# A change to a kernel

A Trainium2 kernel in raw Bass. Each change is traced through the code before it is run; then its result is given, and at the end why.

## The inputs

The reference program's inputs, by name, type and shape:

~~~text
L0_attn_x: float32 [2, 1024, 256]
L0_attn_W_key: float32 [64, 256]
L0_attn_W_value: float32 [64, 256]
L0_attn_W_output: float32 [256, 64]
L0_attn_W_shift: float32 [256, 256]
L0_attn_gate: float32 [256]
L0_attn_time_decay: float32 [64]
L0_attn_time_first: float32 [64]
L0_attn_ln_gamma: float32 [256]
L0_attn_ln_beta: float32 [256]
L0_ffn_W0: float32 [1024, 256]
L0_ffn_bias0: float32 [1024]
L0_ffn_W1: float32 [256, 1024]
L0_ffn_bias1: float32 [256]
L1_attn_Wq: float32 [256, 256]
L1_attn_bq: float32 [256]
L1_attn_Wk: float32 [256, 256]
L1_attn_bk: float32 [256]
L1_attn_Wv: float32 [256, 256]
L1_attn_bv: float32 [256]
L1_attn_Wo: float32 [256, 256]
L1_attn_bo: float32 [256]
L1_ffn_gate_w: float32 [8, 256]
L1_ffn_expert_fc1: float32 [8, 176, 256]
L1_ffn_expert_fc2: float32 [8, 176, 256]
L1_ffn_expert_proj: float32 [8, 256, 176]
L1_ffn_shared_fc1: float32 [704, 256]
L1_ffn_shared_fc2: float32 [704, 256]
L1_ffn_shared_proj: float32 [256, 704]
L1_ffn_shared_gate_w: float32 [1, 256]
~~~

## The kernel

This version passes the check below. Parts that the changes do not touch are left out, as marked.

~~~python
from contextlib import ExitStack
import math
import numpy as np
import concourse.bass as bass
from concourse import mybir
F32, F16 = mybir.dt.float32, mybir.dt.float16
ALU, ACT, AX = mybir.AluOpType, mybir.ActivationFunctionType, mybir.AxisListType
P = 128
B, T, D = 2, 1024, 256
KD = D // P
GT = 4
GW = GT * P
NG = B * T // GW
FF = 1024
FC = FF // P
NST = 64
NE, FE, FS = 8, 176, 704
FM = NE * FE + FS
MC = -(-FM // P)
ML = FM - (MC - 1) * P
NR = NE + 1
# ... lines 22 to 32 stand in the diff
WS = 2.0 ** 8
US = 2.0 ** 4
CS = 2.0 ** 8
SEL = US / (WS * CS)
# ... lines 37 to 45 left out
O_PR = O_F2 + KD * FM
O_AQ = O_PR + MC * D
O_AK = O_AQ + KD * D
O_AV = O_AK + KD * D
O_AO = O_AV + KD * D
# ... lines 51 to 57 stand in the diff
S_B0, S_LW, S_U, S_BQ, S_BK = 0, FC, FC + 1, FC + 2, FC + 4
SCOLS = FC + 6
R_B1, R_G, R_GAM, R_BET, R_BV, R_BO = range(6)
def block_kernel(nc, x_in, w_in, small_in, rows_in, ident_in, sel_in, order_in, masks_in, alibi_in, out):
    ctx = ExitStack()
    with ctx:
        def sb(name, shape, dt):
            return ctx.enter_context(nc.sbuf_tensor(name, shape, dt))
        def sem(name):
            return ctx.enter_context(nc.semaphore(name))
        shared = sb("shared", [P, SHARED // 4], F32)
        def part_of_shared():
            at = [0]
            def part(name, shape, dt):
# ... lines 72 to 74 left out
                assert at[0] <= SHARED, (name, at[0])
# ... lines 76 to 82 left out
        wkv_part, moe_part, att_part = part_of_shared(), part_of_shared(), part_of_shared()
# ... lines 84 to 91 left out
        ve = sb("ve", [P, GT], F32)
        rstd = sb("rstd", [P, GT], F32)
# ... lines 94 to 98 left out
        small = sb("small", [P, SCOLS], F32)
        rows = sb("rows", [P, 6, D], F32)
        ident = sb("ident", [P, P], F16)
# ... lines 102 to 104 left out
        hT = sb("hT", [P, FC, GW], F16)
# ... lines 106 to 129 left out
        zh = wkv_part("zh", [P, GT, D], F16)
        zl = wkv_part("zl", [P, GT, D], F16)
        zTh = wkv_part("zTh", [P, KD, GW], F16)
        zTl = wkv_part("zTl", [P, KD, GW], F16)
        ka = wkv_part("ka", [NST, GW], F32)
        ev = wkv_part("ev", [NST, GW], F32)
        zve = sb("zve", [P, GT], F32)
        zrstd = sb("zrstd", [P, GT], F32)
        kb = wkv_part("kb", [NST, GW], F32)
        wkv = wkv_part("wkv", [NST, GW], F32)
        decay = sb("decay", [NST, 1], F32)
        decayw = wkv_part("decayw", [NST, GW], F32)
        nu = sb("nu", [NST, 1], F32)
# ... lines 143 to 163 stand in the diff
        low_banks = [ctx.enter_context(nc.psum_tensor(f"bank{i}", [P, 512], F32)) for i in range(2)]
        mid = ctx.enter_context(nc.psum_tensor("mid", [P, 4, 512], F32))
        bank = [low_banks[0][:], low_banks[1][:]] + [mid[:, i, :] for i in range(4)]
        ybank = ctx.enter_context(nc.psum_tensor("ybank", [P, 2, 512], F32))
        tp = bank[0].bitcast(F16).rearrange("p (k c) -> p k c", k=KD)
        order4 = order[:].unsqueeze(1).to_broadcast([P, GT, NE])
        tp2 = bank[1].bitcast(F16).rearrange("p (k c) -> p k c", k=KD)
# ... lines 171 to 177 left out
        x_done = sem("x_done")
# ... lines 179 to 181 left out
        ve_done = sem("ve_done")
        rstd_done = sem("rstd_done")
# ... lines 184 to 238 left out
        p32_done = sem("p32_done")
        ph_done = sem("ph_done")
        pl_done = sem("pl_done")
# ... lines 242 to 251 stand in the diff
        mt_ready = sem("mt_ready")
        mT_done = sem("mT_done")
        st_ready = sem("st_ready")
        exp_done = sem("exp_done")
        pv_done = sem("pv_done")
# ... lines 257 to 259 left out
        att_done = sem("att_done")
        ah_done = sem("ah_done")
        al_done = sem("al_done")
        ath_ready = sem("ath_ready")
        atl_ready = sem("atl_ready")
# ... lines 265 to 273 stand in the diff
        def tiles(g, t=0, n=GT):
            return bass.ds(g * GT + t, n)
        def W(parts, col, n, rows_=P):
            return parts[0:rows_, col:col + n]
        def row(i, n):
            return rows[:, i:i + 1, :].to_broadcast([P, n, D])
        def pe_transpose_high(pe, n):
            pe.wait_ge(nh_done, n + 1)
            for t in range(GT):
                for k in range(KD):
                    last = nc.tensor.transpose(tp[:, k, t * P:(t + 1) * P], nh[:, t, k * P:(k + 1) * P], ident[:])
            last.then_inc(th_ready, 1)
        def pe_transpose_low(pe, n, ns):
            pe.wait_ge(nl_done, ns + 1)
            pe.wait_ge(xTh_done, n + 1)
            for t in range(GT):
                for k in range(KD):
                    last = nc.tensor.transpose(tp[:, k, t * P:(t + 1) * P], nl[:, t, k * P:(k + 1) * P], ident[:])
# ... lines 292 to 306 left out
        def pe_ffn(pe, n, f, g, steps):
# ... lines 308 to 315 left out
            def project(c):
                pe.wait_ge(gelu_done, FC * f + c + 1)
                if c == 0:
                    pe.wait_ge(x_done, n + 1)
# ... lines 320 to 336 left out
        def pe_moe(pe, n, ns, m, g, steps):
# ... lines 338 to 351 left out
            def project(c):
                rows_ = P if c < MC - 1 else ML
                pe.wait_ge(ul_done, MC * m + c + 1)
                if c == 0:
                    pe.wait_ge(x_done, n + 1)
# ... lines 357 to 375 left out
        def pe_wkv(pe, n, ns, q, b):
            pe.wait_ge(xTh_done, n + 2)
            pe.wait_ge(xTl_done, ns + 2)
            for j in range(2):
                if j == 0:
                    pe.wait_ge(x_done, n + 1)
# ... lines 382 to 410 left out
            for j in range(2):
                pe.wait_ge(stl_done, q + j + 1)
                if j == 1:
                    pe.wait_ge(x_done, n + 2)
# ... lines 415 to 420 left out
        def act_round(act, n):
# ... lines 422 to 424 left out
            nc.scalar.copy(nh[:], n32[:]).then_inc(nh_done, 1)
        def act_high_out(act, n, g):
            act.wait_ge(th_ready, n + 1)
            nc.scalar.copy(xTh[:, :, tokens(g)], tp).then_inc(xTh_done, 1)
# ... lines 429 to 431 left out
        def act_routes_out(act, m):
            act.wait_ge(ct_ready, m + 1)
            nc.scalar.copy(cT[:], tp[0:2 * NR, 0, :]).then_inc(cT_done, 1)
        def act_weights(act, r):
            for j in range(RING):
                act.wait_ge(w_in_done[j], 16 * (r + 1))
                nc.scalar.activation(wh[:, bass.ds((RING * r + j) * WCH, WCH)], stage[:, j, :], ACT.Copy,
                                     scale=WS).then_inc(w_high, 1)
        def act_ffn(act, f, steps):
            for c in range(FC):
                act.wait_ge(h_ready, FC * f + c + 1)
                nc.scalar.activation(hT[:, c, :], bank[2 + c % 4], ACT.Gelu, bias=small[:, S_B0 + c:S_B0 + c + 1],
                                     scale=1 / WS).then_inc(gelu_done, 1)
                for step in steps.get(c, ()):
                    step(act)
        def act_moe(act, m, steps):
            for c in range(MC):
                rows_ = P if c < MC - 1 else ML
                act.wait_ge(h1_ready, MC * m + c + 1)
                nc.scalar.activation(sg[0:rows_, c % 2, :], bank[2 + c % 2][0:rows_, :], ACT.Silu,
                                     scale=1 / WS).then_inc(silu_done, 1)
                act.wait_ge(u32_done, MC * m + c + 1)
                nc.scalar.copy(uh[0:rows_, c % 2, :], u32[0:rows_, c % 2, :]).then_inc(uh_done, 1)
                for step in steps.get(c, ()):
                    step(act)
        def act_wkv(act, q):
            for j in range(2):
# ... lines 459 to 461 left out
                nc.scalar.copy(zh[:], zn[:]).then_inc(zh_done, 1)
# ... lines 463 to 465 left out
                nc.scalar.copy(zTh[:], tp2).then_inc(zTh_done, 1)
            for j in range(2):
                act.wait_ge(kv_ready, q + j + 1)
                nc.scalar.activation(ka[:], bank[2 + j][0:NST, :], ACT.Exp, scale=-1 / WS).then_inc(ek_done, 1)
# ... lines 470 to 472 left out
                nc.scalar.copy(sth[:, j, :], st32[:, j, :]).then_inc(sth_done, 1)
# ... lines 474 to 476 left out
        def dve_moments(dve, n, g, first=False):
            dve.wait_ge(x_done, 1 if first else n - 2)
# ... lines 479 to 482 left out
            dve.sem_inc(wait_carrier, 1)
# ... lines 484 to 487 left out
            nc.vector.tensor_scalar(ve[:], mv[:, :, 1], EPS, None, ALU.add).then_inc(ve_done, 1)
        def dve_scale(dve, n, g):
            dve.wait_ge(rstd_done, n + 1)
# ... lines 491 to 504 left out
        def dve_skip(dve, n, j):
            dve.wait_ge(n32_done, n + 1)
            nc.vector.tensor_tensor(R[:, j, :, :], n32[:], omg[:].unsqueeze(1).to_broadcast([P, GT, D]),
                                    ALU.mult).then_inc(R_done, 1)
        def dve_routes(dve, m):
# ... lines 510 to 539 left out
            nc.vector.tensor_tensor(s1[:], s1[:], s2[:], ALU.add).then_inc(rt_sel, 1)
            nc.vector.tensor_scalar(comb[:, :, NE:NR], er[:, :, NE:NR], 1.0, None, ALU.add).then_inc(rt_sel, 1)
# ... lines 542 to 545 left out
            nc.vector.tensor_scalar(comb[:, :, NE:NR], er[:, :, NE:NR], CS, None, ALU.mult).then_inc(comb_done, 1)
# ... lines 547 to 558 left out
        def dve_ffn_sum(dve, n, f, g):
            dve.wait_ge(y_ready, n + 1)
            for h in range(2):
                nc.vector.scalar_tensor_tensor(t16[:, h, :].rearrange("p (t d) -> p t d", t=2),
                                               ybank[:, h, :].rearrange("p (t d) -> p t d", t=2), 1 / WS,
                                               row(R_B1, 2), ALU.mult, ALU.add).then_inc(t16_done, 1)
# ... lines 565 to 569 left out
            last.then_inc(x_done, 1)
        def dve_sum(dve, n, g, factor):
# ... lines 572 to 576 left out
            last.then_inc(x_done, 1)
        def dve_moe(dve, m, steps):
            for c in range(MC):
# ... lines 580 to 582 left out
                nc.vector.tensor_tensor(pr[0:rows_, c % 2, :], bank[4 + c % 2][0:rows_, :], sg[0:rows_, c % 2, :],
                                        ALU.mult).then_inc(pr_done, 1)
                dve.wait_ge(pr_done, MC * m + c + 1)
                nc.vector.tensor_tensor(u32[0:rows_, c % 2, :], bank[1][0:rows_, :], pr[0:rows_, c % 2, :],
                                        ALU.mult).then_inc(u32_done, 1)
                for step in steps.get(c, ()):
                    step(dve)
        def dve_wkv(dve, n, q, b):
            for j in range(2):
# ... lines 592 to 598 left out
                nc.vector.tensor_tensor(z[:], z[:], R[:, j, :, :], ALU.add).then_inc(wk_step, 1)
# ... lines 600 to 604 left out
                dve.sem_inc(wait_carrier, 1)
# ... lines 606 to 609 left out
                nc.vector.tensor_scalar(zve[:], mv[:, :, 1], EPS, None, ALU.add).then_inc(zve_done, 1)
# ... lines 611 to 630 left out
            for j in range(2):
                dve.wait_ge(ek_done, q + j + 1)
                nc.vector.tensor_scalar(kb[:], ka[:], 1.0, None, ALU.add).then_inc(wk2_step, 1)
# ... lines 634 to 636 left out
                nc.vector.scalar_tensor_tensor(wkv[:], bank[4 + j][0:NST, :], 1 / WS, ev[:], ALU.mult,
                                               ALU.mult).then_inc(wk2_step, 1)
                dve.wait_ge(wk2_step, 2 * (q + j) + 2)
                nc.vector.tensor_tensor_scan(st32[:, j, :], decayw[:], wkv[:],
                                             0.0 if j == 0 else st32[:, 0, GW - 1:GW], ALU.mult,
                                             ALU.add).then_inc(st_done, 1)
                dve.wait_ge(sth_done, q + j + 1)
                nc.vector.tensor_tensor(stl[:, j, :], st32[:, j, :], sth[:, j, :], ALU.subtract).then_inc(stl_done, 1)
            for j in range(2):
                dve_sum(dve, n + j, 2 * b + j, 1 / WS)
        def pool_root(pool, n, src, dst, src_done, dst_done):
            pool.wait_ge(src_done, n + 1)
            nc.gpsimd.tensor_tensor(dst[:], src[:], mhalf[:], ALU.pow).then_inc(dst_done, 1)
        def pool_moe(pool, m, steps):
            for c in range(MC):
                rows_ = P if c < MC - 1 else ML
                pool.wait_ge(uh_done, MC * m + c + 1)
                nc.gpsimd.tensor_tensor(ul[0:rows_, c % 2, :], u32[0:rows_, c % 2, :], uh[0:rows_, c % 2, :],
                                        ALU.subtract).then_inc(ul_done, 1)
                for step in steps.get(c, ()):
# ... lines 657 to 667 stand in the diff
        def pe_qkv(pe, n, ns, a, g):
            pe.wait_ge(xTh_done, n + 1)
            pe.wait_ge(xTl_done, ns + 1)
            for i, off in enumerate((O_AQ, O_AK)):
                for m in range(KD):
# ... lines 673 to 675 left out
                    for k in range(KD):
                        for j, (ws, xs) in enumerate(((wh, xTh), (wh, xTl), (wl, xTh))):
                            last = nc.tensor.matmul(bank[2 + o % 2], W(ws, off + k * D + m * P, P),
# ... lines 679 to 682 left out
            pe.wait_ge(v_done, a + 1)
            for t in range(GT):
                for j, (xs, ws) in enumerate(((xTh, wh), (xTh, wl), (xTl, wh))):
                    for k in range(KD):
                        last = nc.tensor.matmul(ybank[:, t // 2, (t % 2) * D:(t % 2 + 1) * D], xs[:, k, tokens(g, t, P)],
# ... lines 688 to 690 left out
        def act_qkv(act, a):
            for o in range(4):
                act.wait_ge(qk_ready, 4 * a + o + 1)
                act.wait_ge(pl_done, 4 * a + o + 1)
                q = o < 2
                m = o % 2
                nc.scalar.activation(p32[:, o % 2, :], bank[2 + o % 2], ACT.Identity,
# ... lines 698 to 779 stand in the diff
                                        skip_group_check=True)
            last.then_inc(st_ready, 1)
        def act_exp(act, u, s):
            c0 = span(s)
            act.wait_ge(pv_done, NS * u + s + 1)
            for j in range(QH):
                e = QH * s + j
                act.wait_ge(st_ready, QH * NS * u + e + 1)
                nc.scalar.activation(prob_t[:, s % 2, j, c0:512], bank[e % 2][:, c0:512], ACT.Exp,
                                     scale=1 / SS).then_inc(exp_done, 1)
        def pe_values(pe, u, par, s):
            qc, kt = STEPS[s]
            c0 = span(s)
# ... lines 793 to 799 stand in the diff
        def act_out(act, u, i):
            act.wait_ge(pv_done, NS * u + (HALF, NS)[i] + 2)
            nc.scalar.copy(o32, ybank[:, 0, :]).then_inc(o32_done, 1)
        def pe_out(pe, u, i):
            pe.wait_ge(o32_done, 2 * u + i + 1)
            for t in range(GT):
                last = nc.tensor.transpose(ybank[:, 1, t * P:(t + 1) * P], o32[:, t * P:(t + 1) * P], ident32[:])
            last.then_inc(ot_ready, 1)
        def dve_out(dve, u, i):
            dve.wait_ge(ot_ready, 2 * u + i + 1)
            ot = ybank[:, 1, :].rearrange("p (t j c) -> p t j c", t=GT, j=QH)
            nc.vector.reciprocal(rec[:], ot[:, :, :, DH]).then_inc(rec_done, 1)
            dve.wait_ge(rec_done, 2 * u + i + 1)
            dst = att[:, bass.ds(u * TT + (QC - 1 - i) * GT, GT), :].rearrange("p t (j c) -> p t j c", j=QH)
# ... lines 814 to 855 stand in the diff
            for t in range(GT):
                for k in range(KD):
                    last = nc.tensor.transpose(tp[:, k, t * P:(t + 1) * P], nh[:, t, k * P:(k + 1) * P], ident[:])
# ... lines 859 to 861 left out
            for t in range(GT):
                for k in range(KD):
                    last = nc.tensor.transpose(tp[:, k, t * P:(t + 1) * P], nl[:, t, k * P:(k + 1) * P], ident[:])
            last.then_inc(atl_ready, 1)
            pe.wait_ge(aTl_done, a + 1)
            pe.wait_ge(x_done, n + 1)
            for t in range(GT):
                for j, (xs, ws) in enumerate(((xTh, wh), (xTh, wl), (xTl, wh))):
                    for k in range(KD):
                        last = nc.tensor.matmul(ybank[:, t // 2, (t % 2) * D:(t % 2 + 1) * D], xs[:, k, tokens(g, t, P)],
# ... lines 872 to 874 left out
        def att_rows(b, j):
            return att[:, bass.ds(b * (H // QH) * TT, H // QH * TT), :].rearrange(
                "p (q t) c -> p t q c", t=TT)[:, j * GT:(j + 1) * GT, :, :]
        def quads(v):
# ... lines 879 to 885 stand in the diff
            act.wait_ge(ath_ready, a + 1)
            nc.scalar.copy(xTh[:, :, tokens(2 * b + j)], tp).then_inc(aTh_done, 1)
        def dve_att_project(dve, n, a, b, j):
# ... lines 889 to 893 left out
            for h in range(2):
                last = nc.vector.scalar_tensor_tensor(n32[:, 2 * h:2 * h + 2, :],
                                                      ybank[:, h, :].rearrange("p (t d) -> p t d", t=2), 1 / WS,
                                                      row(R_BO, 2), ALU.mult, ALU.add)
# ... lines 898 to 900 left out
            nc.vector.tensor_tensor(xs, xs, n32[:], ALU.add).then_inc(x_done, 1)
# ... lines 902 to 917 left out
        def pool_next(n):
            return {0: lambda e: pool_root(e, n, ve, rstd, ve_done, rstd_done)}
# ... lines 920 to 922 left out
        def _(sp):
            sp.dma_start(small[:], small_in).then_inc(const_done, 16)
            sp.dma_start(rows[:], rows_in).then_inc(const_done, 16)
            sp.dma_start(ident[:], ident_in).then_inc(const_done, 16)
# ... lines 927 to 930 left out
            sp.dma_start(masks[:], masks_in).then_inc(const_done, 16)
            with sp.Fori(1, NWG) as r:
                for j in range(RING):
# ... lines 934 to 958 stand in the diff
                             x[:, g * GT:(g + 1) * GT, :]).then_inc(out_done, 16)
            sp.wait_ge(out_done, 16 * NG)
        @block.gpsimd
        def _(pool):
            nc.gpsimd.memset(mhalf[:], -0.5).then_inc(pool_set, 1)
            pool.wait_ge(pool_set, 1)
            with pool.Fori(0, 5) as n:
                pool_root(pool, n, ve, rstd, ve_done, rstd_done)
            with pool.Fori(0, B) as b:
                pool_root(pool, 5 + 2 * b, ve, rstd, ve_done, rstd_done)
                for j in range(2):
                    pool_root(pool, 2 * b + j, zve, zrstd, zve_done, zrstd_done)
                pool_root(pool, 6 + 2 * b, ve, rstd, ve_done, rstd_done)
            with pool.Fori(9, 13) as n:
                pool_root(pool, n, ve, rstd, ve_done, rstd_done)
# ... lines 974 to 981 stand in the diff
        @block.tensor
        def _(pe):
            pe.wait_ge(const_done, 6 * 16)
            pe.sem_inc(pv_done, 2)
            pe_transpose_high(pe, 0)
            pe.wait_ge(w_low, 3)
            with pe.Fori(0, NG - 1) as g:
                pe_ffn(pe, g, g, g, {4: [lambda e: pe_transpose_high(e, g + 1)]})
            pe_ffn(pe, 3, 3, 3, {4: [lambda e: pe_transpose_high(e, 4)], 6: [lambda e: pe_transpose_low(e, 4, 0)]})
            with pe.Fori(0, B) as b:
# ... lines 992 to 1002 left out
            def pe_moe_layer(n0, m0, last):
# ... lines 1004 to 1006 left out
                with pe.Fori(0, NG - 1) as g:
# ... lines 1008 to 1012 left out
            pe_moe_layer(12, 0, merged(*[moe_prepare(pe_next(16 + k, SPLIT[16] + k), at)
                                         for k, at in enumerate(LAST_AT)]))
            pe.wait_ge(xTl_done, SPLIT[16] + 3)
            pe_transpose_high(pe, 19)
            pe_transpose_low(pe, 19, SPLIT[16] + 3)
            pe.wait_ge(x_done, 17)
# ... lines 1019 to 1030 stand in the diff
            pe_unit(pe, NQ - 2, 0, NQ // 2 - 1)
            pe_unit(pe, NQ - 1, 1, NQ // 2 - 1, nxt=False)
            with pe.Fori(0, NG) as g:
                pe_att_project(pe, 16 + g, g, g)
# ... lines 1035 to 1038 left out
        def _(act):
            for g in range(NG):
                act.dma_start(x[:, g * GT:(g + 1) * GT, :],
                              x_in[g * GW:(g + 1) * GW, :].rearrange("(t p) d -> p t d", p=P)).then_inc(x_in_done, 16)
            act.sem_inc(exp_done, 2)
            act_weights(act, 0)
            act.wait_ge(const_done, 6 * 16)
            nc.scalar.activation(eg[:], rows[:, R_G, :], ACT.Exp, scale=-1.0).then_inc(act_set, 1)
            nc.scalar.activation(decay[:], small[0:NST, S_LW:S_LW + 1], ACT.Exp).then_inc(act_set, 1)
            nc.scalar.activation(nu[:], small[0:NST, S_U:S_U + 1], ACT.Exp).then_inc(act_set, 1)
            nc.scalar.activation(bq4[:], small[:, S_BQ:S_BQ + KD], ACT.Copy, scale=SS / math.sqrt(DH)).then_inc(act_set, 1)
            nc.scalar.copy(ident32[:], ident[:]).then_inc(act_set, 1)
# ... lines 1051 to 1066 left out
            with act.Fori(0, NG - 1) as g:
# ... lines 1068 to 1071 left out
            def act_moe_layer(n0, m0, last):
                act_exp_routes(act, m0)
                act_routes_out(act, m0)
                with act.Fori(0, NG - 1) as g:
# ... lines 1076 to 1078 left out
                         MC - 1: [lambda e: act_routes_out(e, m0 + g + 1)]}))
                act_moe(act, m0 + NG - 1, last)
            act_moe_layer(12, 0, merged(*[moe_prepare(act_next(16 + k, k), at) for k, at in enumerate(LAST_AT)]))
            act_round(act, 19)
# ... lines 1083 to 1089 stand in the diff
            act_unit(act, NQ - 2, 0)
            act_unit(act, NQ - 1, 1, nxt=False)
            with act.Fori(0, B) as b:
                for j in range(2):
# ... lines 1094 to 1098 left out
        def _(dve):
            nc.vector.memset(decayw[:], 1.0).then_inc(set_done, 1)
            dve.wait_ge(x_in_done, 16 * NG)
            dve.sem_inc(x_done, 1)
            dve.sem_inc(mx_done, 2)
# ... lines 1104 to 1109 stand in the diff
            nc.vector.tensor_scalar(gsc[:], eg[:], 1.0, None, ALU.add).then_inc(set_done, 1)
            dve.wait_ge(set_done, 2)
            nc.vector.tensor_scalar(decayw[:], decayw[:], decay[:], None, ALU.mult).then_inc(set_done, 1)
            nc.vector.tensor_scalar(nu[:], nu[:], -1.0, None, ALU.mult).then_inc(set_done, 1)
            nc.vector.reciprocal(gsc[:], gsc[:]).then_inc(set_done, 1)
            dve.wait_ge(set_done, 5)
            nc.vector.tensor_scalar(omg[:], gsc[:], -1.0, 1.0, ALU.mult, ALU.add).then_inc(set_done, 1)
            dve.wait_ge(set_done, 6)
            nc.vector.tensor_scalar(gsc[:], gsc[:], 1 / WS, None, ALU.mult).then_inc(set_done, 1)
            dve.wait_ge(set_done, 7)
            dve_weights(dve, 1)
            with dve.Fori(0, NG - 1) as g:
# ... lines 1122 to 1139 left out
            with dve.Fori(0, NG - 1) as g:
# ... lines 1141 to 1146 left out
            def dve_moe_layer(n0, m0, last):
                s0 = SPLIT[n0]
                dve_routes(dve, m0)
                with dve.Fori(0, NG - 1) as g:
                    dve_moe(dve, m0 + g, merged(
                        moe_prepare(dve_next(n0 + g + 1, s0 + g + 1, g + 1), 1),
                        {8: [lambda e: dve_routes(e, m0 + g + 1)]}))
                    dve_sum(dve, n0 + g, g, 0.5 / (WS * US))
                dve_moe(dve, m0 + NG - 1, last)
# ... lines 1156 to 1170 stand in the diff
            dve_unit(dve, NQ - 2)
            dve_unit(dve, NQ - 1, nxt=False)
            with dve.Fori(0, B) as b:
                for j in range(2):
                    dve_att_project(dve, 16 + 2 * b + j, 2 * b + j, b, j)
            dve_normalise(dve, 20, 0)
            dve_low(dve, 20, SPLIT[20])
            dve_low_out(dve, SPLIT[20], 0)
            dve_moe_layer(20, NG, {})
# ... lines 1180 to 1185 stand in the diff
    proj[0:NE * FE] = i["L1_ffn_expert_proj"].transpose(0, 2, 1).reshape(NE * FE, D)
    proj[NE * FE:FM] = i["L1_ffn_shared_proj"].T
    w = np.zeros((P, WCOLS), np.float32)
    for at, part in ((O_W0, cols(i["L0_ffn_W0"].T, KD)), (O_W1, cols(i["L0_ffn_W1"].T, FC)),
                     (O_SH, cols(i["L0_attn_W_shift"].T, KD)), (O_WK, cols(i["L0_attn_W_key"].T, KD)),
# ... lines 1191 to 1197 stand in the diff
    small = np.zeros((P, SCOLS), np.float32)
# ... lines 1199 to 1206 stand in the diff
    ident = np.eye(P, dtype=np.float16)
    sel = np.zeros((2 * NR, MC * P), np.float16)
    for j in range(FM):
        e = min(j // FE, NE)
        sel[e, j] = sel[NR + e, j] = SEL
    order = np.broadcast_to(np.arange(NE, 0, -1, dtype=np.float32), (P, NE))
    upper = np.triu(np.full((P, P), MASK, np.float16), 1)
    masks = np.stack([upper, upper.T], 1)
    slopes = np.array([2.0 ** (-0.5 * (h + 1)) for h in range(H)], np.float32)
    scaled = np.tile(slopes, B).astype(np.float64) * SS
# ... lines 1217 to 1228 stand in the diff
    import concourse.bacc as bacc
    from concourse.bass_utils import run_bass_kernel_spmd
    nc = bacc.Bacc("TRN2", target_bir_lowering=False, num_devices=1)
    arrays = {f"in_{k}": np.ascontiguousarray(v) for k, v in packed(inputs).items()}
    args = [nc.dram_tensor(k, a.shape, mybir.dt.from_np(a.dtype), kind="ExternalInput").ap() for k, a in arrays.items()]
    out = nc.dram_tensor("out_x", (B * T, D), F32, kind="ExternalOutput").ap()
    block_kernel(nc, *args, out)
    r = run_bass_kernel_spmd(nc, [arrays], core_ids=[0])
    return r.results[0]["out_x"].reshape(B, T, D)
~~~

## The check

Each version is built for the chip and then run in the instruction-level simulator with its race detector on. The run must end, and the outputs must be finite and agree with the reference within bounds. A version can fail by a data race, a semaphore race, a deadlock, NaN or inf, wrong values, a read of memory that it has not written, or a refusal by the build. The simulator fills memory that was never written with NaN and refuses most reads of bytes that still belong to an earlier tile.

## Change 1, to the kernel above

~~~diff
--- before.py
+++ after.py
@@ -22,11 +22,13 @@
 H = 16
 DH = D // H
 TT = T // P
+HH = H // 2
 QH = 4
 NQ = B * H // QH
 VW = DH + 1
 KR = 4 + 3 * DH
 QC = T // 512
+MU = QH * TT
 SS = 16.0
 MASK = -60000.0
 EPS = 1e-5
@@ -51,7 +53,7 @@
 WCOLS = O_AO + KD * D
 WCH = 1000
 RING = 4
-SHARED = 48 * 1024
+SHARED = 49 * 1024
 NCHUNK = WCOLS // WCH
 NWG = NCHUNK // RING
 assert WCOLS % WCH == 0 and NCHUNK % RING == 0
@@ -143,21 +145,21 @@
         st32 = wkv_part("st32", [NST, 2, GW], F32)
         sth = wkv_part("sth", [NST, 2, GW], F16)
         stl = wkv_part("stl", [NST, 2, GW], F16)
-        qop = att_part("qop", [P, 2, QH, T], F16)
-        kop = att_part("kop", [P, 2, QH, T], F16)
+        qop = att_part("qop", [P, QC, QH * 512], F16).rearrange("p q (j c) -> p q j c", j=QH)
+        kop = att_part("kop", [P, QC, QH * 512], F16).rearrange("p q (j c) -> p q j c", j=QH)
+        vals = att_part("vals", [P, B * 2 * TT * HH * VW], F32)
+        vals_by = vals.rearrange("p (m t h c) -> p m t h c", m=B * 2, t=TT, h=HH)
         prob_t = att_part("prob_t", [P, 2, QH * 512], F32).rearrange("p a (j c) -> p a j c", j=QH)
         rest = prob_t.rearrange("p a j c -> p (a j c)")
         p32 = rest[:, 0:2 * GW].rearrange("p (a c) -> p a c", a=2)
         psplit = rest[:, 2 * GW:4 * GW].bitcast(F16).rearrange("p (a h c) -> p a h c", a=2, h=2)
-        vst = hT[:].rearrange("p a b -> p (a b)").bitcast(F32)[:, 0:GT * H * VW].rearrange(
-            "p (t h c) -> p t h c", t=GT, h=H)
-        vq = hT[:].rearrange("p a b -> p (a b)").bitcast(F32)[:, 0:2 * TT * QH * VW].rearrange(
-            "p (a r) -> p a r", a=2)
         att = stage_raw[:].rearrange("p (t d) -> p t d", d=QH * DH)
         o32 = t16[:].rearrange("p a b -> p (a b)").bitcast(F32)
-        mxs = sb("mxs", [P, QH * TT], F32)
-        mneg = sb("mneg", [P, QH * TT], F16)
-        mT = sb("mT", [QH * TT, 2, P], F16)
+        mxs = sb("mxs", [P, MU], F32)
+        mneg = sb("mneg", [P, QC, MU // QC], F16)
+        vq = hT[:, 1:1 + 2 * TT * QH * VW * 2 // GW + 1, :].rearrange("p a b -> p (a b)").bitcast(F32)[
+            :, 0:2 * TT * QH * VW].rearrange("p (a t r) -> p a t r", a=2, t=TT)
+        mT = hT[0:MU // QC, 0, :].rearrange("p (a h c) -> p a h c", a=2, h=QC)
         masks = sb("masks", [P, 2, P], F16)
         rec = sb("rec", [P, GT, QH], F32)
         bq4 = sb("bq4", [P, KD], F32)
@@ -242,10 +244,13 @@
         v_ready = sem("v_ready")
         v_done = sem("v_done")
         scratch_done = [sem(f"scratch_done{i}") for i in range(2)]
-        vscratch_done = sem("vscratch_done")
-        ones_in = sem("ones_in")
+        pos_done = sem("pos_done")
+        ones_done = sem("ones_done")
+        vones_done = sem("vones_done")
+        vq_done = sem("vq_done")
         op_in = [sem(f"op_in{i}") for i in range(2)]
-        m_in = [sem(f"m_in{i}") for i in range(2)]
+        ql_in = [sem(f"ql_in{i}") for i in range(2)]
+        m_in = [[sem(f"m_in{i}{h}") for h in range(QC)] for i in range(2)]
         s_ready = sem("s_ready")
         mx_done = sem("mx_done")
         mneg_done = sem("mneg_done")
@@ -265,9 +270,7 @@
         aTh_done = sem("aTh_done")
         aTl_done = sem("aTl_done")
         ob_done = sem("ob_done")
-        qs_dram = nc.dram_tensor("scratch_q", [2, B * D, T], F16).ap()
-        ks_dram = nc.dram_tensor("scratch_k", [2, B * D, T], F16).ap()
-        vs_dram = nc.dram_tensor("scratch_v", [NQ, T, QH * VW], F32).ap()
+        op_dram = nc.dram_tensor("scratch_operands", [2, B * 2, KR * HH, T], F16).ap()
         RT_STEPS = 16
         def tokens(g, t=0, n=GW):
             return bass.ds(g * GW + t * P, n)
@@ -657,11 +660,13 @@
                     step(pool)
         STEPS = [(qc, kt) for qc in reversed(range(QC)) for kt in range(4 * (qc + 1))]
         NS = len(STEPS)
-        MU = QH * TT
-        SLOTS = QH * (NS - 3)
-        M_AT = [round(MU * min(1.0, e / SLOTS)) for e in range(QH * NS + 1)]
+        HEAVY = MU // QC
+        M_SLOTS = {}
+        for v in range(MU):
+            slot = 2 + 28 * v // HEAVY if v < HEAVY else 31 + 17 * (v - HEAVY) // HEAVY
+            M_SLOTS.setdefault(slot, []).append(v)
+        M_OUT = sum(len(vs) for slot, vs in M_SLOTS.items() if slot < QH * (4 * QC + 2))
         HALF = 4 * QC
-        IN_DMAS = 9
         def span(s):
             qc, kt = STEPS[s]
             return max(0, kt * P - qc * 512)
@@ -698,82 +703,93 @@
                                      bias=bq4[:, m:m + 1] if q else small[:, S_BK + m:S_BK + m + 1],
                                      scale=SS / math.sqrt(DH) / WS if q else 1 / WS).then_inc(p32_done, 1)
                 act.wait_ge(p32_done, 4 * a + o + 1)
-                act.wait_ge(scratch_done[o % 2], 32 * (2 * a + o // 2 + 1))
+                act.wait_ge(scratch_done[o % 2], 48 * (2 * a + o // 2 + 1))
                 nc.scalar.copy(psplit[:, o % 2, 0, :], p32[:, o % 2, :]).then_inc(ph_done, 1)
-        def dve_qkv(dve, a):
+        def dve_qkv(dve, a, b, j):
             for o in range(4):
                 dve.wait_ge(ph_done, 4 * a + o + 1)
                 nc.vector.tensor_tensor(psplit[:, o % 2, 1, :], p32[:, o % 2, :], psplit[:, o % 2, 0, :],
                                         ALU.subtract).then_inc(pl_done, 1)
             dve.wait_ge(v_ready, a + 1)
-            dve.wait_ge(vscratch_done, 64 * (a + 1))
-            for t in range(GT):
-                last = nc.vector.scalar_tensor_tensor(
-                    vst[:, t, :, 0:DH], ybank[:, t // 2, (t % 2) * D:(t % 2 + 1) * D].rearrange("p (h c) -> p h c", h=H),
-                    1 / WS, rows[:, R_BV, :].rearrange("p (h c) -> p h c", h=H), ALU.mult, ALU.add)
+            for t in range(GT):
+                for m in range(2):
+                    last = nc.vector.scalar_tensor_tensor(
+                        vals_by[:, bass.ds(2 * b + m, 1), j * GT + t, :, 0:DH].rearrange("p m h c -> p (m h) c"),
+                        ybank[:, t // 2, (t % 2) * D + m * P:(t % 2) * D + (m + 1) * P].rearrange(
+                            "p (h c) -> p h c", h=HH), 1 / WS,
+                        rows[:, R_BV, m * P:(m + 1) * P].rearrange("p (h c) -> p h c", h=HH), ALU.mult, ALU.add)
             last.then_inc(v_done, 1)
+        PLACES = (((0, 2), (1,)), ((0, 1), (2,)))
         def sp_qkv(sp, a, b, j):
             for o in range(4):
-                dst = qs_dram if o < 2 else ks_dram
                 for part, done in ((0, ph_done), (1, pl_done)):
                     sp.wait_ge(done, 4 * a + o + 1 + 2 * part)
-                    sp.dma_start(dst[part, bass.ds(b * D + (o % 2) * P, P), j * GW:(j + 1) * GW],
-                                 psplit[:, o % 2, part, :]).then_inc(scratch_done[o % 2], 16)
-            sp.wait_ge(v_done, a + 2)
-            for quad in range(H // QH):
-                dst = vs_dram[bass.ds(b * (H // QH) + quad, 1), j * GW:(j + 1) * GW, :]
-                sp.dma_start(dst.rearrange("u (t p) c -> p (u t) c", p=P),
-                             vst[:, :, quad * QH:(quad + 1) * QH, :].rearrange("p t h c -> p t (h c)")
-                             ).then_inc(vscratch_done, 16)
-        def sp_operands(sp, u, par):
-            for c, (op, src, parts) in enumerate(((qop, qs_dram, (0, 1, 0)), (kop, ks_dram, (0, 0, 1)))):
-                sp.dma_start(op[0:4, par, :, :], alibi_in[c, 0:4, bass.ds(u * QH, QH), :]).then_inc(op_in[par], 16)
-                for i, part in enumerate(parts):
-                    sp.dma_start(op[4 + i * DH:4 + (i + 1) * DH, par, :, :],
-                                 src[part, bass.ds(u * QH * DH, QH * DH), :].rearrange("(j d) n -> d j n", d=DH)
-                                 ).then_inc(op_in[par], 16)
-            sp.dma_start(vq[:, par, :].rearrange("p (t c) -> p t c", t=TT),
-                         vs_dram[bass.ds(u, 1), :, :].rearrange("u (t p) c -> p (u t) c", p=P)).then_inc(op_in[par], 16)
+                    for place in PLACES[o // 2][part]:
+                        row0 = (4 + place * DH) * HH
+                        dst = op_dram[o // 2, bass.ds(2 * b + o % 2, 1), row0:row0 + P, j * GW:(j + 1) * GW]
+                        sp.dma_start(dst.rearrange("m r n -> r (m n)"),
+                                     psplit[:, o % 2, part, :]).then_inc(scratch_done[o % 2], 16)
+        def sp_load(sp, i, par, c, q, done):
+            op = (qop, kop)[c]
+            src = op_dram[c, bass.ds(i, 1), :, q * 512:(q + 1) * 512].rearrange("m (r h) n -> r (m h) n", h=HH)
+            sp.dma_start(op[64 * par:64 * par + KR, q, :, :], src[:, par * QH:(par + 1) * QH, :]).then_inc(done, 16)
+        def sp_load_upper(sp, i, par):
+            sp_load(sp, i, par, 1, 1, op_in[par])
+            sp_load(sp, i, par, 0, 1, op_in[par])
+        def sp_load_lower(sp, i, par):
+            sp_load(sp, i, par, 1, 0, op_in[par])
+            sp_load(sp, i, par, 0, 0, ql_in[par])
+        def block_of(v):
+            return v % HEAVY // GT, GT * (QC - 1 - v // HEAVY) + v % GT
         def pe_max_block(pe, u, par, v):
-            j, qt = v // TT, v % TT
+            j, qt = block_of(v)
+            r0 = 64 * par
             pe.wait_ge(mx_done, MU * u + v + 1)
             dst = mid[:, 2 * (v % 2):2 * (v % 2) + 2, :]
             n = (qt + 1) * P
-            for k0 in range(0, n, 512):
-                w = min(512, n - k0)
-                nc.tensor.matmul(dst[:, k0 // 512, 0:w], qop[0:KR, par, j, qt * P:(qt + 1) * P],
-                                 kop[0:KR, par, j, k0:k0 + w], start=True, stop=False, skip_group_check=True)
+            for q in range(-(-n // 512)):
+                w = min(512, n - q * 512)
+                nc.tensor.matmul(dst[:, q, 0:w], qop[r0:r0 + KR, qt // GT, j, (qt % GT) * P:(qt % GT + 1) * P],
+                                 kop[r0:r0 + KR, q, j, 0:w], start=True, stop=False, skip_group_check=True)
             nc.tensor.matmul(dst[:, qt // 4, (qt % 4) * P:(qt % 4 + 1) * P], ident[:], masks[:, 0, :],
                              start=False, stop=True, skip_group_check=True).then_inc(s_ready, 1)
         def dve_max_block(dve, u, v):
-            qt = v % TT
+            qt = block_of(v)[1]
             dve.wait_ge(s_ready, MU * u + v + 1)
             flat = mid[:, 2 * (v % 2):2 * (v % 2) + 2, :].rearrange("p a b -> p (a b)")
             nc.vector.tensor_reduce(mxs[:, v:v + 1], flat[:, 0:(qt + 1) * P], AX.X, ALU.max).then_inc(mx_done, 1)
-        def dve_max_end(dve, u):
-            dve.wait_ge(mx_done, MU * (u + 1) + 2)
+        def dve_max_end(dve, u, h):
+            dve.wait_ge(mx_done, MU * u + (h + 1) * HEAVY + 2)
             if not isinstance(u, int) or u:
-                dve.wait_ge(mt_ready, u)
-            nc.vector.tensor_scalar(mneg[:], mxs[:], -1.0, None, ALU.mult).then_inc(mneg_done, 1)
-        def pe_max_end(pe, u):
-            pe.wait_ge(mneg_done, u + 1)
-            if not isinstance(u, int) or u:
-                pe.wait_ge(att_done, 2 * u - 1)
-            nc.tensor.transpose(ybank[0:MU, 1, 0:P // 2].bitcast(F16), mneg[:], ident[:]).then_inc(mt_ready, 1)
-        def act_max_end(act, u, par):
-            act.wait_ge(mt_ready, u + 1)
-            nc.scalar.copy(mT[:, par, :], ybank[0:MU, 1, 0:P // 2].bitcast(F16)).then_inc(mT_done, 1)
-        def sp_max_row(sp, u, par):
-            sp.wait_ge(mT_done, u + 1)
-            sp.dma_start(qop[KR:KR + 1, par, :, :].rearrange("p j n -> p (j n)"), mT[:, par, :]).then_inc(m_in[par], 16)
+                dve.wait_ge(mt_ready, 2 * u - 1 + h)
+            nc.vector.tensor_scalar(mneg[:, h, :], mxs[:, h * HEAVY:(h + 1) * HEAVY], -1.0, None,
+                                    ALU.mult).then_inc(mneg_done, 1)
+        def pe_max_end(pe, u, h):
+            pe.wait_ge(mneg_done, 2 * u + h + 1)
+            if h:
+                pe.wait_ge(att_done, 2 * u + 1)
+                pe.wait_ge(mT_done, 2 * u + 1)
+            elif not isinstance(u, int) or u:
+                pe.wait_ge(mT_done, 2 * u)
+            nc.tensor.transpose(ybank[0:HEAVY, 1, 0:P // 2].bitcast(F16), mneg[:, h, :], ident[:]).then_inc(mt_ready, 1)
+        def act_max_end(act, u, par, h):
+            act.wait_ge(mt_ready, 2 * u + h + 1)
+            nc.scalar.copy(mT[:, par, h, :], ybank[0:HEAVY, 1, 0:P // 2].bitcast(F16)).then_inc(mT_done, 1)
+        def sp_max_row(sp, u, par, h):
+            sp.wait_ge(mT_done, 2 * u + h + 1)
+            row0 = 64 * par + KR
+            sp.dma_start(qop[row0:row0 + 1, QC - 1 - h, :, :].rearrange("p j c -> p (j c)"),
+                         mT[:, par, h, :]).then_inc(m_in[par][h], 16)
         def pe_scores(pe, u, par, s, j):
             qc, kt = STEPS[s]
             c0 = span(s)
             e = QH * s + j
             pe.wait_ge(exp_done, QH * NS * u + e + 1)
             diag = kt >= 4 * qc
-            last = nc.tensor.matmul(bank[e % 2][:, c0:512], kop[0:KR + 1, par, j, kt * P:(kt + 1) * P],
-                                    qop[0:KR + 1, par, j, qc * 512 + c0:(qc + 1) * 512], start=True, stop=not diag,
+            r0 = 64 * par
+            last = nc.tensor.matmul(bank[e % 2][:, c0:512],
+                                    kop[r0:r0 + KR + 1, kt // GT, j, (kt % GT) * P:(kt % GT + 1) * P],
+                                    qop[r0:r0 + KR + 1, qc, j, c0:512], start=True, stop=not diag,
                                     skip_group_check=True)
             if diag:
                 last = nc.tensor.matmul(bank[e % 2][:, c0:c0 + P], ident[:], masks[:, 1, :], start=False, stop=True,
@@ -793,7 +809,7 @@
             pe.wait_ge(exp_done, QH * NS * u + QH * (s + 1) + 2)
             for j in range(QH):
                 last = nc.tensor.matmul(ybank[32 * j:32 * j + VW, 0, c0:512],
-                                        vq[:, par, (kt * QH + j) * VW:(kt * QH + j + 1) * VW],
+                                        vq[:, par, kt, j * VW:(j + 1) * VW],
                                         prob_t[:, s % 2, j, c0:512], start=(kt == 0), stop=(kt == 4 * qc + 3),
                                         skip_group_check=True)
             last.then_inc(pv_done, 1)
@@ -814,42 +830,53 @@
             nc.vector.tensor_tensor(dst, ot[:, :, :, 0:DH], rec[:].unsqueeze(3).to_broadcast([P, GT, QH, DH]),
                                     ALU.mult).then_inc(att_done, 1)
         def pe_unit(pe, u, par, i, nxt=True):
-            pe.wait_ge(m_in[par], 16 * (i + 1))
+            pe.wait_ge(vq_done, u + 1)
+            pe.wait_ge(m_in[par][0], 16 * (i + 1))
             for s in range(NS):
+                if s == HALF:
+                    pe.wait_ge(m_in[par][1], 16 * (i + 1))
                 for j in range(QH):
                     pe_scores(pe, u, par, s, j)
-                    if nxt:
-                        if s == 0 and j == 0:
-                            pe.wait_ge(op_in[1 - par], 16 * IN_DMAS * (i + par + 1))
-                        for v in range(M_AT[QH * s + j], M_AT[QH * s + j + 1]):
-                            pe_max_block(pe, u + 1, 1 - par, v)
+                    for v in M_SLOTS.get(QH * s + j, ()) if nxt else ():
+                        if v == 0:
+                            pe.wait_ge(op_in[1 - par], 48 * (i + par + 1))
+                        if v == HEAVY:
+                            pe.wait_ge(ql_in[1 - par], 16 * (i + par + 1))
+                        pe_max_block(pe, u + 1, 1 - par, v)
+                if s == 1:
+                    pe_max_end(pe, u, 1)
+                if s == HALF and nxt:
+                    pe_max_end(pe, u + 1, 0)
                 if s == HALF + 1:
-                    if not nxt:
-                        pe.wait_ge(att_done, 2 * u)
+                    pe.wait_ge(mT_done, 2 * u + (3 if nxt else 2))
                     pe_out(pe, u, 0)
                 if s >= 1:
                     pe_values(pe, u, par, s - 1)
-                if s == HALF + 2 and nxt:
-                    pe_max_end(pe, u + 1)
             pe_values(pe, u, par, NS - 1)
-            if nxt:
-                pe.wait_ge(mT_done, u + 2)
-            pe.wait_ge(att_done, 2 * u + 1)
+            pe.wait_ge(att_done, 2 * u + 2)
             pe_out(pe, u, 1)
         def act_unit(act, u, par, nxt=True):
             for s in range(NS):
                 act_exp(act, u, s)
+                if s == 1:
+                    act_max_end(act, u, par, 1)
                 if s == HALF:
+                    if nxt:
+                        act_max_end(act, u + 1, 1 - par, 0)
                     act_out(act, u, 0)
-                if s == HALF + 2 and nxt:
-                    act_max_end(act, u + 1, 1 - par)
             act_out(act, u, 1)
         def dve_unit(dve, u, nxt=True):
             if nxt:
-                for v in range(MU):
+                for v in range(HEAVY):
                     dve_max_block(dve, u + 1, v)
-                dve_max_end(dve, u + 1)
+                dve_max_end(dve, u + 1, 0)
+                for v in range(HEAVY, M_OUT):
+                    dve_max_block(dve, u + 1, v)
             dve_out(dve, u, 0)
+            if nxt:
+                for v in range(M_OUT, MU):
+                    dve_max_block(dve, u + 1, v)
+                dve_max_end(dve, u + 1, 1)
             dve_out(dve, u, 1)
         def pe_att_project(pe, n, a, g):
             pe.wait_ge(ah_done, a + 1)
@@ -879,7 +906,7 @@
             return v[:].rearrange("p t (q c) -> p t q c", c=QH * DH)
         def act_att_project(act, a, b, j):
             act.wait_ge(al_done, a + 1)
-            act.wait_ge(att_done, 2 * NQ)
+            act.wait_ge(att_done, 2 * NQ + 1)
             for t in range(GT):
                 last = nc.scalar.copy(quads(nh)[:, t], att_rows(b, j)[:, t])
             last.then_inc(ah_done, 1)
@@ -934,25 +961,32 @@
                     sp.wait_ge(w_low, RING * r + j - (RING - 1))
                     sp.dma_start(stage[:, j, :], w_in[:, bass.ds((RING * r + j) * WCH, WCH)]).then_inc(w_in_done[j], 16)
             sp.wait_ge(x_done, 17)
-            for par in range(2):
-                sp.dma_start(kop[KR:KR + 1, par, :, :], alibi_in[1, 4:5, 0:QH, :]).then_inc(ones_in, 16)
-                sp.sem_inc(scratch_done[par], 32)
-            sp.sem_inc(vscratch_done, 64)
+            for c in range(2):
+                sp.dma_start(op_dram[c, :, 0:4 * HH, :], alibi_in[c]).then_inc(pos_done, 16)
+                sp.sem_inc(scratch_done[c], 48)
             with sp.Fori(0, B) as b:
                 for j in range(2):
                     sp_qkv(sp, 2 * b + j, b, j)
+            sp.wait_ge(pos_done, 32)
             for par in range(2):
-                sp.wait_ge(scratch_done[par], 32 * (2 * NG + 1))
-            sp.wait_ge(vscratch_done, 64 * (NG + 1))
-            sp_operands(sp, 0, 0)
-            sp_operands(sp, 1, 1)
-            sp_max_row(sp, 0, 0)
+                sp.wait_ge(scratch_done[par], 48 * (2 * NG + 1))
+            sp.wait_ge(ones_done, 1)
+            for par in range(2):
+                sp_load_upper(sp, 0, par)
+                sp_load_lower(sp, 0, par)
+            sp_max_row(sp, 0, 0, 0)
+            sp_max_row(sp, 0, 0, 1)
             with sp.Fori(0, NQ // 2 - 1) as i:
                 for par in range(2):
-                    sp_max_row(sp, 2 * i + par + 1, 1 - par)
-                    sp.wait_ge(pv_done, NS * (2 * i + par + 1) + 2)
-                    sp_operands(sp, 2 * i + par + 2, par)
-            sp_max_row(sp, NQ - 1, 1)
+                    u = 2 * i + par
+                    sp.wait_ge(st_ready, QH * (NS * u + HALF))
+                    sp_load_upper(sp, i + 1, par)
+                    sp_max_row(sp, u + 1, 1 - par, 0)
+                    sp.wait_ge(st_ready, QH * NS * (u + 1))
+                    sp_load_lower(sp, i + 1, par)
+                    sp_max_row(sp, u + 1, 1 - par, 1)
+            sp_max_row(sp, NQ - 1, 1, 0)
+            sp_max_row(sp, NQ - 1, 1, 1)
             for g in range(NG):
                 sp.wait_ge(x_done, 22 + g)
                 sp.dma_start(out[g * GW:(g + 1) * GW, :].rearrange("(t p) d -> p t d", p=P),
@@ -974,8 +1008,22 @@
             with pool.Fori(0, NG - 1) as g:
                 pool_moe(pool, g, moe_prepare(pool_next(13 + g), 1))
             pool_moe(pool, NG - 1, merged(*[moe_prepare(pool_next(16 + k), at) for k, at in enumerate(LAST_AT)]))
-            for n in (19, 20):
-                pool_root(pool, n, ve, rstd, ve_done, rstd_done)
+            pool.wait_ge(x_done, 17)
+            nc.gpsimd.memset(kop.rearrange("p q j c -> p (q j c)"), 1.0).then_inc(ones_done, 1)
+            pool_root(pool, 19, ve, rstd, ve_done, rstd_done)
+            def pool_values(i, par):
+                nc.gpsimd.tensor_copy(vq[:, par, :, :],
+                                      vals_by[:, bass.ds(i, 1), :, par * QH:(par + 1) * QH, :].rearrange(
+                                          "p m t h c -> p (m t) (h c)")).then_inc(vq_done, 1)
+            pool.wait_ge(v_done, NG + 1)
+            pool.wait_ge(vones_done, 1)
+            for par in range(2):
+                pool_values(0, par)
+            with pool.Fori(0, NQ // 2 - 1) as i:
+                for par in range(2):
+                    pool.wait_ge(pv_done, NS * (2 * i + par + 1) + 2)
+                    pool_values(i + 1, par)
+            pool_root(pool, 20, ve, rstd, ve_done, rstd_done)
             with pool.Fori(0, NG - 1) as g:
                 pool_moe(pool, NG + g, moe_prepare(pool_next(21 + g), 1))
             pool_moe(pool, 2 * NG - 1, {})
@@ -1019,12 +1067,13 @@
             with pe.Fori(0, NG) as g:
                 pe_qkv(pe, 16 + g, SPLIT[16] + g, g, g)
             pe.wait_ge(v_done, NG + 1)
-            pe.wait_ge(op_in[0], 16 * IN_DMAS)
+            pe.wait_ge(op_in[0], 48)
+            pe.wait_ge(ql_in[0], 16)
             for v in range(MU):
                 pe_max_block(pe, 0, 0, v)
-            pe_max_end(pe, 0)
-            pe.wait_ge(mT_done, 1)
-            pe.wait_ge(ones_in, 32)
+            pe_max_end(pe, 0, 0)
+            pe.wait_ge(ones_done, 1)
+            pe.wait_ge(vones_done, 1)
             with pe.Fori(0, NQ // 2 - 1) as i:
                 pe_unit(pe, 2 * i, 0, i)
                 pe_unit(pe, 2 * i + 1, 1, i)
@@ -1083,7 +1132,7 @@
             act_high_out(act, 19, 3)
             with act.Fori(0, NG) as a:
                 act_qkv(act, a)
-            act_max_end(act, 0, 0)
+            act_max_end(act, 0, 0, 0)
             with act.Fori(0, NQ // 2 - 1) as i:
                 act_unit(act, 2 * i, 0)
                 act_unit(act, 2 * i + 1, 1)
@@ -1104,6 +1153,7 @@
             dve.sem_inc(pl_done, 2)
             dve.sem_inc(v_done, 1)
             dve.sem_inc(al_done, 1)
+            dve.sem_inc(att_done, 1)
             dve_normalise(dve, 0, 0, first=True)
             dve_weights(dve, 0)
             dve.wait_ge(act_set, 5)
@@ -1156,15 +1206,17 @@
                 dve_sum(dve, n0 + NG - 1, NG - 1, 0.5 / (WS * US))
             dve_moe_layer(12, 0, merged(*[moe_prepare(dve_next(16 + k, SPLIT[16] + k, k), at)
                                           for k, at in enumerate(LAST_AT)]))
-            nc.vector.memset(vst[:, :, :, DH:VW], 1.0)
             dve_normalise(dve, 19, 3)
             dve_low(dve, 19, SPLIT[16] + 3)
             dve_low_out(dve, SPLIT[16] + 3, 3)
-            with dve.Fori(0, NG) as a:
-                dve_qkv(dve, a)
-            for v in range(MU):
-                dve_max_block(dve, 0, v)
-            dve_max_end(dve, 0)
+            nc.vector.memset(vals.rearrange("p (r c) -> p r c", c=VW)[:, :, DH:VW], 1.0).then_inc(vones_done, 1)
+            with dve.Fori(0, B) as b:
+                for j in range(2):
+                    dve_qkv(dve, 2 * b + j, b, j)
+            for h in range(2):
+                for v in range(h * HEAVY, (h + 1) * HEAVY):
+                    dve_max_block(dve, 0, v)
+                dve_max_end(dve, 0, h)
             with dve.Fori(0, NQ // 2 - 1) as i:
                 dve_unit(dve, 2 * i)
                 dve_unit(dve, 2 * i + 1)
@@ -1180,6 +1232,7 @@
 def packed(i):
     def cols(w, chunks):
         return w.reshape(chunks, P, -1).transpose(1, 0, 2).reshape(P, -1)
+    by_dim = np.arange(D).reshape(2, HH, DH).transpose(0, 2, 1).reshape(D)
     fc1 = np.concatenate([i["L1_ffn_expert_fc1"].reshape(NE * FE, D), i["L1_ffn_shared_fc1"]], 0).T
     fc2 = np.concatenate([i["L1_ffn_expert_fc2"].reshape(NE * FE, D), i["L1_ffn_shared_fc2"]], 0).T
     proj = np.zeros((MC * P, D), np.float32)
@@ -1191,7 +1244,8 @@
                      (O_WV, cols(i["L0_attn_W_value"].T, KD)),
                      (O_RT, cols(np.concatenate([i["L1_ffn_gate_w"], i["L1_ffn_shared_gate_w"]], 0).T, KD)),
                      (O_F1, cols(fc1, KD)), (O_F2, cols(fc2, KD)), (O_PR, cols(proj, MC)),
-                     (O_AQ, cols(i["L1_attn_Wq"].T, KD)), (O_AK, cols(i["L1_attn_Wk"].T, KD)),
+                     (O_AQ, cols(i["L1_attn_Wq"][by_dim].T, KD)),
+                     (O_AK, cols(i["L1_attn_Wk"][by_dim].T, KD)),
                      (O_AV, cols(i["L1_attn_Wv"].T, KD)), (O_AO, cols(i["L1_attn_Wo"].T, KD))):
         w[:, at:at + part.shape[1]] = part
     w[0:NST, O_WO:O_WO + D] = i["L0_attn_W_output"].T
@@ -1199,8 +1253,8 @@
     small[:, S_B0:S_B0 + FC] = i["L0_ffn_bias0"].reshape(FC, P).T
     small[0:NST, S_LW] = i["L0_attn_time_decay"]
     small[0:NST, S_U] = i["L0_attn_time_first"]
-    small[:, S_BQ:S_BQ + KD] = i["L1_attn_bq"].reshape(KD, P).T
-    small[:, S_BK:S_BK + KD] = i["L1_attn_bk"].reshape(KD, P).T
+    small[:, S_BQ:S_BQ + KD] = i["L1_attn_bq"][by_dim].reshape(KD, P).T
+    small[:, S_BK:S_BK + KD] = i["L1_attn_bk"][by_dim].reshape(KD, P).T
     rows = np.stack([i["L0_ffn_bias1"], i["L0_attn_gate"], i["L0_attn_ln_gamma"], i["L0_attn_ln_beta"],
                      i["L1_attn_bv"], i["L1_attn_bo"]])
     rows = np.broadcast_to(rows, (P,) + rows.shape)
@@ -1217,12 +1271,12 @@
     high = scaled.astype(np.float16)
     low = ((scaled - high) * T).astype(np.float16)
     pos = np.arange(T)
-    alibi = np.zeros((2, 5, B * H, T), np.float16)
+    alibi = np.zeros((2, 4, B * H, T), np.float16)
     alibi[0, 0], alibi[0, 2] = high[:, None], low[:, None]
     alibi[0, 1], alibi[0, 3] = -pos, -pos / T
     alibi[1, 0], alibi[1, 2] = pos, pos / T
     alibi[1, 1], alibi[1, 3] = high[:, None], low[:, None]
-    alibi[1, 4] = 1.0
+    alibi = alibi.reshape(2, 4, 2 * B, HH, T).transpose(0, 2, 1, 3, 4).reshape(2, 2 * B, 4 * HH, T)
     return {"x": i["L0_attn_x"].reshape(B * T, D), "w": w, "small": small, "rows": rows, "ident": ident, "sel": sel,
             "order": order, "masks": masks, "alibi": alibi}
 def kernel(**inputs):
~~~

### Trace

1. Hunks in order.
 - Constants HH=8, MU=32; SHARED 48 to 49 KiB.
 - qop/kop re-laid as [P, QC, QH, 512], with the two parities at partitions 0 and 64. New `vals`. mT moves into hT; mneg is split into halves.
 - Semaphores pos_done, ones_done, vones_done, vq_done, ql_in and m_in[par][h] added; one `op_dram` scratch.
 - Max-block schedule M_SLOTS/M_OUT.
 - qkv, loads, max blocks, max end and row DMA take halves.
 - pe/act/dve_unit reordered; the att_done threshold rises by one with a seed.
 - SP loop, Pool memset and `pool_values`, PE/ACT/DVE prologues.
 - Host: `by_dim` permutation, alibi reshaped.

2. Space in `shared`: qop 2·2048·2 = 8192 B, kop 8192 B, vals 4·8·8·17·4 = 17408 B, prob_t 16384 B. The sum is 50176 = 49·1024, so `assert at[0] <= SHARED` holds exactly. `shared` itself is +1024 B, and outside it mT's own 512 B is gone; the SBUF total cannot be formed.

3. hT views. vq needs 1088 fp32 = 2176 fp16; slice 1:6 gives 2560. mT uses hT[0:16,0,:], 512 = 2·2·128. They are disjoint. FC is 8, so the slice fits.

4. Is the DRAM operand layout consistent? `by_dim` orders columns (m, d, h). A 128-row block lands at `(4 + place*DH)*HH`, and `(r h) n -> r (m h) n` recovers d in r and head in h. PLACES give q (high, low, high) and k (high, high, low), as the old parts (0,1,0) and (0,0,1). Three DMAs per o give 48; the seed is 48; the waits 48·(2a+o//2+1) match, and the final 48·9 covers 8 rounds plus the seed. Weights and biases of q and k are permuted alike; v is not, and `vals_by` splits it as m·128 + h·16. The unit index u = 2i+par = 4b+2m+par matches att's rows.

5. Who writes the ones row? Pool memsets all of kop to 1.0 after `x_done` 17, when the MoE buffers sharing those bytes are finished with (the sums follow the last matmuls). SP waits `ones_done` before loading rows 64·par to 64·par+51; rows 52 and 116 stay 1.0. PE waits `ones_done` before scores. Row KR of qop comes from sp_max_row, guarded by m_in.

6. Operand legality: K = 52 or 53 at start 0 or 64, the same for both operands, within a 64-row tile. Could row tiles 0 and 64 write one bank at once, which the Trainium skill's PSUM page warns of? Scores go to bank 0/1, the other parity's max blocks to mid. A bank changes parity only after its reader: exp_done for scores, mx_done for mid. No such pair is open.

7. Slots: HEAVY=16, NS=12, 48 slots. v=0 at slot 2, v=15 at 28, v=16 at 31, v=31 at 46. Slots below 40 hold 16+9 = 25 blocks, so M_OUT=25. PE issues `pe_out(u,0)` after slot 39; DVE does blocks 0..24 before `dve_out(u,0)`. The orders agree. v=27 needs the maximum of v=25, which DVE makes after that dve_out, already fed by PE.

8. Does PSUM ybank bank 1 change hands safely? In unit u its users are mt(u,1) at s=1, mt(u+1,0) at s=8, pe_out(u,0) at s=9, pe_out(u,1) at the end. Guards: `att_done 2u+1` (seed 1 plus 2u outs) and `mT_done 2u+1`; then `mT_done 2u+2`; then `mT_done 2u+3` (2u+2 without a next unit); then `att_done 2u+2`. For u=0: 1, 1, 2, 3, 2. For u=7: 15, 15, no second transpose, 16, 16. Each equals the previous reader's count. act_att_project's 2·NQ+1 = 17 also matches.

9. mneg reuse: writing (u',h) waits mt_ready 2u'-1+h, the earlier transpose of that half: u'=1 waits 1 and 2. Unit 0 skips this, and mneg_done 1 and 2 reach PE in the same order.

10. Is there a cycle between SP and PE? SP at u waits st_ready 4·(12u+8), loads upper i+1, sends the row (u+1,0), waits st_ready 48(u+1), loads lower, then waits mT (u+1,1), made at s=1 of unit u+1. PE in unit u+1 needs op_in at slot 2 and ql_in at slot 31; both loads precede that mT wait. It needs m_in[..][1] only at s=8, after s=1. For unit 0, both parities are loaded up front. ACT after exp(1) waits the transpose that PE issues after the scores of s=1; PE's next scores then get their exps. At s=8 PE issues the transpose and values(7), so act_out can proceed. No cycle appears.

11. Are the early reloads safe? kop and qop half 1 are read only in qc=1, the first 8 steps; unit u's own max blocks ran in unit u-1. After 32 scores they are free. Half 0 is reloaded after all 48. op_in totals 48 per load (two upper, one lower) and is waited at 48(i+par+1): the full count, which the skill's DMA page requires. The next load on that semaphore is issued only after a PE step behind that wait.

12. mT rewrite: ACT's next write to a slot follows a PE transpose issued after PE passed that slot's m_in wait two units earlier. Row order: block_of gives row j·4+t, and the destination j·512+t·128+c agrees.

13. Values: ones by vones_done, data by v_done 5. `pool_values` writes vq[par]; unit u waits vq_done u+1. Reuse waits pv_done 12(2i+par+1)+2, all values of that unit with the seed 2. tensor_copy reads SBUF only and stays within each core's partitions, so the GPSIMD page's cross-core hazard does not arise. The vals memset follows DVE's sums, after PE and ACT are done with the aliased WKV bytes.

14. Weighing: the riskiest access is SP's reload of half 1 while unit u still runs; `st_ready` at 4·(12u+8) closes it. The bank 1 exchange is closed by the att_done/mT_done counts. What remains open is the unseen SBUF total and omitted uses of renamed waits. The printed lines forecast a pass.

Verdict before the run: it passes the check (chance of passing: 80 in 100).

### Result

The version passed the check.

## Why change 1 passed

A near version failed with a data race:

~~~text
RaceCondition: Serialization hazard (Pool instruction with Q7 core 0 writing SBUF partitions 32-47 then Pool instruction with Q7 core 2 writing SBUF partitions 32-47): the earlier instruction is Pool instruction #102 and engine Pool is only synchronized with Pool instructions through #101 when the current instruction issues; two Q7 cores both reading, or both writing, the same 16 SBUF partitions at the same time can corrupt data and hang the Pool engine (seen on trn2 hardware). Make the Pool engine wait for the earlier instruction's completion before it issues the current one.
Earlier instruction:
[cut]
~~~

From that version to this one:

~~~diff
--- before.py
+++ after.py
@@ -666,4 +666,5 @@
             slot = 2 + 28 * v // HEAVY if v < HEAVY else 31 + 17 * (v - HEAVY) // HEAVY
             M_SLOTS.setdefault(slot, []).append(v)
+        M_OUT = sum(len(vs) for slot, vs in M_SLOTS.items() if slot < QH * (4 * QC + 2))
         HALF = 4 * QC
         def span(s):
@@ -870,9 +871,9 @@
                     dve_max_block(dve, u + 1, v)
                 dve_max_end(dve, u + 1, 0)
-                for v in range(HEAVY, HEAVY + 6):
+                for v in range(HEAVY, M_OUT):
                     dve_max_block(dve, u + 1, v)
             dve_out(dve, u, 0)
             if nxt:
-                for v in range(HEAVY + 6, MU):
+                for v in range(M_OUT, MU):
                     dve_max_block(dve, u + 1, v)
                 dve_max_end(dve, u + 1, 1)
@@ -1009,7 +1010,5 @@
             pool_moe(pool, NG - 1, merged(*[moe_prepare(pool_next(16 + k), at) for k, at in enumerate(LAST_AT)]))
             pool.wait_ge(x_done, 17)
-            for par in range(2):
-                last = nc.gpsimd.memset(kop[64 * par + 32:64 * par + 64, :, :, :].rearrange("p q j c -> p (q j c)"), 1.0)
-            last.then_inc(ones_done, 1)
+            nc.gpsimd.memset(kop.rearrange("p q j c -> p (q j c)"), 1.0).then_inc(ones_done, 1)
             pool_root(pool, 19, ve, rstd, ve_done, rstd_done)
             def pool_values(i, par):
~~~

The deciding rule comes from the message: two Q7 cores must not both write the same 16 SBUF partitions unless Pool waits for the earlier instruction. Cores are counted from the operand's start partition. The GPSIMD page of the Trainium skill adds that consecutive Pool instructions are no barrier between cores.

The `M_OUT` hunks change only how many blocks DVE does before `dve_out(dve, u, 0)`; they touch no Pool instruction, so they do not bear on this message. The ones fill does. The near version filled `kop[64 * par + 32:64 * par + 64, :, :, :]`, so the first memset starts at partition 32 and core 0 writes 32-47. `pool_root(pool, 19, ve, rstd, ve_done, rstd_done)` follows. Its output `rstd` starts at partition 0, so core 2 writes 32-47. The only wait between them is on `ve_done`, which DVE raises without waiting for `ones_done`, and Pool never waits on `ones_done`. The message names exactly core 0, then core 2, on 32-47, with instruction #102 not synchronized. The listing is cut, but in the printed Pool code only the first memset starts at partition 32, and `pool_root` 19 is the next Pool instruction that starts at partition 0.

`nc.gpsimd.memset(kop.rearrange("p q j c -> p (q j c)"), 1.0).then_inc(ones_done, 1)` starts at partition 0 and covers all 128. Each core then writes its own 16 partitions in the memset, in `pool_root` and in `pool_values`, so no overlap between cores remains. Rows 52 and 116 still hold the ones, because the loads stop at 51 and 115.

On a chip. No chip run of this version is shown, and a pass in the simulator leaves that open.

The trace in hindsight. The forecast was right. 

Step 13 came nearest to the deciding point, with "stays within each core's partitions", but applied it only to `pool_values`. Step 5 noted that Pool "memsets all of kop" without asking which core writes which partitions or what follows on Pool, so the real risk was closed only in passing. Step 14 called SP's reload the riskiest access; the near run broke elsewhere.

Step 2 left the total outside `shared` open, and the build's acceptance settles that. Step 13's claim that engines are done with the aliased bytes rested partly on left-out lines; the simulator reported no race there. The row-tile question of step 6 is settled for the simulator only.

To carry over. When a Pool instruction's operand starts at a different partition from its unsynchronized Pool neighbours, count the Q7 cores from each start. Check that no two cores write, or read, the same 16 partitions without Pool having waited for the earlier instruction's completion, or drained, between them.
